# A change to a kernel

A Trainium2 kernel in raw Bass. Each change is traced through the code before it is run; then its result is given, and at the end why.

## The inputs

The reference program's inputs, by name, type and shape:

~~~text
x: float32 [8, 128, 512]
itok_B_1_7: int32 [8]
itok_Bx16_0_63: int32 [8, 16]
itok_B_207_1644: int32 [8]
L0_cond_weight: float32 [512, 512]
L0_cond_bias: float32 [512]
L0_cond_lora_a_weights: float32 [8, 16, 512]
L0_cond_lora_b_weights: float32 [8, 512, 16]
L0_cond_scaling_factors: float32 [8]
L0_attn_w_qkv: float32 [768, 512]
L0_attn_b_qkv: float32 [768]
L0_attn_w_dense: float32 [512, 512]
L0_attn_b_dense: float32 [512]
L0_cond2_Wq: float32 [4096, 512]
L0_cond2_Wk: float32 [1024, 512]
L0_cond2_Wv: float32 [1024, 512]
L0_cond2_Wo: float32 [512, 4096]
L0_cond2_q_norm_w: float32 [128]
L0_cond2_k_norm_w: float32 [128]
L0_cond2_k_cache: float32 [64, 32, 8, 128]
L0_cond2_v_cache: float32 [64, 32, 8, 128]
L0_ffn_W: float32 [512, 512]
L0_ffn_b: float32 [512]
L0_ffn_A: float32 [64, 512]
L0_ffn_B: float32 [512, 64]
L0_ffn_gate_w: float32 [4, 512]
L0_ffn_gate_b: float32 [4]
~~~

## The kernel

This version passes the check below. Parts that the changes do not touch are left out, as marked.

~~~python
from contextlib import ExitStack
import numpy as np
import concourse.bass as bass
from concourse import mybir
ALU = mybir.AluOpType
ACT = mybir.ActivationFunctionType
AX = mybir.AxisListType
F32 = mybir.dt.float32
F32R = mybir.dt.float32r
BF16 = mybir.dt.bfloat16
I32 = mybir.dt.int32
P = 128
B, S, D = 8, 128, 512
KT = D // P
H1, G1, D1 = 32, 8, 16
R1 = 16
C1 = 8
QKV1 = (H1 + 2 * G1) * D1
G, REP, HD = 8, 4, 128
PAGES, PSIZE, NPP = 64, 32, 16
L = PSIZE * NPP
LT = L // P
NT = LT + 1
# ... lines 24 to 29 stand in the diff
MAXR, NR = 64, 4
W3 = D + NR + MAXR
def wait(eng, sem, value):
    if isinstance(value, int) and value <= 0:
        return
    eng.wait_ge(sem, value)
def hold(eng):
    eng.nop(nofuse=True)
def wide(ap, n):
# ... lines 39 to 45 stand in the diff
        ps = ctx.enter_context(nc.psum_tensor("a_ps", [P, 8, 512], F32))
        SC, PT, CTX, M0, M1, M2 = (0, 1), (2, 3), 4, 5, 6, 7
        NQK = H1 + G1
        wc = sb("wc", [P, KT, D])
        wq = sb("wq", [P, KT, QKV1])
        wd = sb("wd", [P, KT, D])
        b_cond = sb("b_cond", [P, KT])
        b_qkv = sb("b_qkv", [P, QKV1])
        b_dense = sb("b_dense", [P, D])
        cos = sb("cos", [P, D1])
        sin = sb("sin", [P, D1])
# ... lines 57 to 63 stand in the diff
        xt = sb("xt", [P, KT, P])
        xin = sb("xin", [P, D])
        low = sb("low", [R1, P])
        yt = sb("yt", [P, KT, P])
        qkv = sb("qkv", [P, QKV1])
        rope_a = sb("rope_a", [P, NQK, D1])
# ... lines 70 to 76 stand in the diff
        mx = sb("mx", [P, H1])
# ... lines 78 to 92 stand in the diff
        qt_ps, kt_ps, qt_sb, bd_sb = sem("qt_ps"), sem("kt_ps"), sem("qt_sb"), sem("bd_sb")
# ... lines 94 to 109 stand in the diff
        rest = ((blocks, "blocks"), (causal, "causal"), (wd, "wd"), (b_dense, "b_dense"))
        load_tables, table_angles, table_products, table_sines = tables(nc, ctx, t, consts)
        @block.sync
        def _(sp):
            sp.dma_start(adapters[:], t["adapters"]).then_inc(ids_in, 16)
            sp.dma_start(pages[:], t["pages"]).then_inc(ids_in, 16)
            def load(b):
                wait(sp, yt_ps, b)
                wait(sp, low_sb, b)
                sp.dma_start(xt[:], t["xt"][:, :, bass.ds(b, 1), :].rearrange("p k b s -> p k (b s)")).then_inc(xt_in, 16)
                a = sp.value_load(adapters[0:1, bass.ds(b, 1)], min_val=0, max_val=7)
                sp.dma_start(la[:], t["la"][bass.ds(a, 1)].rearrange("a (k p) r -> p (a k) r", p=P)).then_inc(xt_in, 16)
                sp.dma_start(lb[:], t["lb"][bass.ds(a, 1)].rearrange("a r o -> (a r) o")).then_inc(xt_in, 16)
                sp.dma_start(ls[:], t["ls"][bass.ds(a, 1)].rearrange("a r o -> (a r) o")).then_inc(xt_in, 16)
            def load_in(b):
                wait(sp, xb_sb, b)
                sp.dma_start(xin[:], t["x"][bass.ds(b, 1)].rearrange("b s d -> (b s) d")).then_inc(xin_in, 16)
# ... lines 127 to 137 stand in the diff
                for dst, name in part:
                    sp.dma_start(dst[:], t[name]).then_inc(signal, 16)
# ... lines 140 to 154 stand in the diff
            def low_rank(a):
                pe.wait_ge(xt_in, 64 * (a + 1))
                wait(pe, xl_sb, a - 2)
                for k in range(KT):
# ... lines 159 to 164 stand in the diff
                    for k in range(KT):
                        pe.matmul(ps[:, M1, o * P:(o + 1) * P], wc[:, k, o * P:(o + 1) * P], xt[:, k],
# ... lines 167 to 178 stand in the diff
            def turn(a):
                pe.wait_ge(rope_done, a + 1)
                for k in range(KT):
                    mm = pe.transpose(ps[:, M1, k * P:(k + 1) * P], qr[:, k * P:(k + 1) * P], ident[:])
                mm.then_inc(qt_ps, 1)
                flat = kr[:].rearrange("p g j d -> p (g j d)")
                for k in range(KT):
                    mm = pe.transpose(ps[:, M2, k * P:(k + 1) * P], flat[:, k * P:(k + 1) * P], ident[:])
                mm.then_inc(kt_ps, 1)
            def scores(b, c):
                if c == 0:
                    pe.wait_ge(qt_sb, b + 1)
                if c % 2 == 0:
                    pe.wait_ge(bd_sb, KT * b + c // 2 + 1)
                wait(pe, masked, 8 * b + c - 1)
# ... lines 194 to 223 stand in the diff
                    mm = pe.matmul(ps[:, M0, :], cxt[:, k], wd[:, k], start=k == 0, stop=k == KT - 1)
                mm.then_inc(de_ps, 1)
            def turn_x1(d):
                pe.wait_ge(x1_sb, d + 1)
                for k in range(KT):
# ... lines 229 to 286 stand in the diff
                act.wait_ge(low_ps, a + 1)
# ... lines 288 to 295 stand in the diff
            def qt_out(a):
                act.wait_ge(qt_ps, a + 1)
                wait(act, sc_ps, 8 * a)
# ... lines 299 to 363 stand in the diff
                dve.tensor_tensor(qr[:], rope_a[:, 0:H1].rearrange("p h d -> p (h d)"),
                                  rope_b[:, 0:H1].rearrange("p h d -> p (h d)"), ALU.add)
                shape = [P, G1, 4, D1]
# ... lines 367 to 372 stand in the diff
                    dve.tensor_tensor(bd[:, k], over(ps[:, M2, k * P:(k + 1) * P], 8), wide(blocks[:], P), ALU.mult).then_inc(bd_sb, 1)
            def mask(b, c):
                dve.wait_ge(sc_ps, 8 * b + c + 1)
                wait(dve, exp_done, 8 * b + c - 1)
                hold(dve)
                for j in range(4):
                    h = 4 * c + j
                    op = dve.tensor_tensor_reduce(sm[:, c % 2, j], ps[:, SC[c % 2], j * P:(j + 1) * P], causal[:], 1.0, MASKED,
                                                  ALU.add, ALU.max, mx[:, h:h + 1])
                op.then_inc(masked, 1)
                dve.wait_ge(masked, 8 * b + c + 1)
# ... lines 384 to 456 stand in the diff
                pool.tensor_tensor(rope_a[:], qk, over(cos[:], NQK), ALU.mult)
# ... lines 458 to 481 stand in the diff
    sem = lambda n: ctx.enter_context(nc.semaphore("t_" + n))
    lens = sb("lens", [P, B], I32)
    lenf = sb("lenf", [P, B])
    key_row = sb("key_row", [P, NT * P])
    token = sb("token", [P, 1])
    inv = sb("inv", [P, HD // 2])
    norms = sb("norms", [P, 2, HD])
# ... lines 489 to 495 left out
    loaded, step, sines = sem("loaded"), sem("step"), sem("sines")
# ... lines 497 to 530 left out
    def table_sines(act):
        act.wait_ge(step, 9)
        act.activation(sine[:], angle[:], ACT.Sin).then_inc(sines, 1)
        act.activation(half_sine[:], angle[:], ACT.Sin, scale=0.5).then_inc(sines, 1)
    return load_tables, table_angles, table_products, table_sines
def phase2_consts(nc, ctx):
    sb = lambda n, s, d: ctx.enter_context(nc.sbuf_tensor(n, s, d))
    return (sb("mask_row", [P, B, NT * P], BF16),
            sb("cw", [P, B, 2, HD], F32), sb("sw", [P, B, 2, HD], F32))
class Item:
# ... lines 541 to 544 left out
        return Item(self.g, self.b + k)
    def before(self):
        if isinstance(self.n, int) and self.n == 0:
            return None
# ... lines 549 to 555 stand in the diff
        sem = lambda n: ctx.enter_context(nc.semaphore("b_" + n))
        ps = ctx.enter_context(nc.psum_tensor("b_ps", [P, 8, 512], F32))
        SC, PT, OT, SM, PJQ, PJK = 0, 2, 4, 5, 6, 7
        NK = NT * P
        CUT = NK // 2
        LEAD = 512 - CUT
        half = sb("half", [P, REP + 1])
        wo_h, wo_l = sb("wo_h", [P, REP, D], F32R), sb("wo_l", [P, REP, D], F32R)
        ck = sb("ck", [P, L])
# ... lines 565 to 574 left out
        sm = sb("sm", [P, 2, NK])
        pf = sb("pf", [P, 2, NK])
        mx, nb = sb("mx", [P, 2, REP]), sb("nb", [P, 2, REP])
        rs, ri = sb("rs", [P, 2, REP]), sb("ri", [P, 2, REP])
        p_h, p_l = sb("p_h", [P, NT, REP * P], F32R), sb("p_l", [P, NT, REP * P], F32R)
        o_h, o_l = sb("o_h", [P, REP * P], F32R), sb("o_l", [P, REP * P], F32R)
        const_sb = sem("const_sb")
        ck_in, cv_in = sem("ck_in"), sem("cv_in")
        wqh_sb, wql_sb, wkvh_sb, wkvl_sb = sem("wqh_sb"), sem("wql_sb"), sem("wkvh_sb"), sem("wkvl_sb")
        woh_sb, wol_sb = sem("woh_sb"), sem("wol_sb")
        k_ps, q_ps, qt_ps, kn_ps = sem("k_ps"), sem("q_ps"), sem("qt_ps"), sem("kn_ps")
        sc_ps, pt_ps, pv_ps, wo_ps = sem("sc_ps"), sem("pt_ps"), sem("pv_ps"), sem("wo_ps")
        qsq_sb, ksq_sb, vnh_sb, vnl_sb = sem("qsq_sb"), sem("ksq_sb"), sem("vnh_sb"), sem("vnl_sb")
        ms_sb, rstd_sb = sem("ms_sb"), sem("rstd_sb")
        qab_sb, qr_sb, kab_sb, kab2_sb, kr_sb = sem("qab_sb"), sem("qr_sb"), sem("kab_sb"), sem("kab2_sb"), sem("kr_sb")
        qth_sb, qtl_sb, kch_sb, kcl_sb = sem("qth_sb"), sem("qtl_sb"), sem("kch_sb"), sem("kcl_sb")
        knh_sb, knl_sb, vch_sb, vcl_sb = sem("knh_sb"), sem("knl_sb"), sem("vch_sb"), sem("vcl_sb")
        mx_sb, nb_sb, exp_sb, ri_sb, pn_sb = sem("mx_sb"), sem("nb_sb"), sem("exp_sb"), sem("ri_sb"), sem("pn_sb")
        ph_sb, pl_sb = sem("ph_sb"), sem("pl_sb")
        oh_sb, ol_sb, h_sb = sem("oh_sb"), sem("ol_sb"), sem("h_sb")
# ... lines 595 to 597 left out
        def slots(eng, slot):
# ... lines 599 to 601 left out
            def head(g):
                for b in range(B):
                    m = Item(g, b)
                    one, two = m.ahead(1), m.ahead(2)
# ... lines 606 to 617 left out
        def _(sp):
            def chunk(g, c):
                if c < KT:
                    wait(sp, wol_sb, KT * (g - 1) + c + 1)
                else:
                    wait(sp, wql_sb, KT * (g + 1))
                    wait(sp, wkvl_sb, g + 1)
                if isinstance(g, int) and g == G:
                    src = t["w3"][c:c + 1]
                else:
                    src = t["w2"][bass.ds(g, 1), c] if c < KT else t["wo2"][bass.ds(g, 1), c - KT]
                sp.dma_start(raw[:, c % KT, 0:src.shape[-1]], src.rearrange("g p n -> (g p) n")).then_inc(raw_in[c % KT], 16)
            def rows(m):
                wait(sp, kcl_sb, m.n)
                pages = kv_dram[m.b, m.g, :, 0:HD * PSIZE].rearrange("j (d s) -> d j s", d=HD)
                sp.dma_start(ck[:].rearrange("p (j s) -> p j s", s=PSIZE), pages).then_inc(ck_in, 16)
                wait(sp, vcl_sb, m.n)
                for q in range(LT):
# ... lines 636 to 643 stand in the diff
                if m and m.b == 7 and one:
                    for c in range(KT, 2 * KT):
                        chunk(m.g + 1, c)
                if not m and one:
                    for c in range(KT, 2 * KT):
                        chunk(0, c)
            slots(sp, slot)
        @block.tensor
        def _(pe):
# ... lines 653 to 656 left out
            def project(m, bank, cols, done):
                for k in range(KT):
                    if m.b == 0 and done is q_ps:
                        pe.wait_ge(wql_sb, KT * m.g + k + 1)
                    mm = three(ps[:, bank, 0:cols.stop - cols.start], (x1t_h[:, m.b, k], x1t_l[:, m.b, k]),
                               (w_h[:, k, cols], w_l[:, k, cols]), k == 0, k == KT - 1)
                mm.then_inc(done, 1)
            def project_q(m):
                wait(pe, qtl_sb, m.n)
                project(m, PJQ, slice(0, REP * HD), q_ps)
            def project_kv(m):
                wait(pe, knl_sb, m.n)
                if m.b == 0:
                    pe.wait_ge(wkvl_sb, m.g + 1)
                project(m, PJK, slice(REP * HD, QKV2), k_ps)
            def turn_q(m):
                pe.wait_ge(qr_sb, m.n + 1)
                for h in range(REP):
                    mm = pe.transpose(ps[:, PJQ, h * P:(h + 1) * P], ra[:, h], ident[:])
                mm.then_inc(qt_ps, 1)
            def turn_new(m):
                pe.wait_ge(kr_sb, m.n + 1)
                pe.transpose(ps[:, PJK, 0:P], ka[:], ident[:]).then_inc(kn_ps, 1)
            def scores(m, h):
# ... lines 681 to 687 left out
                for bank, place, keys in ((SC, slice(LEAD, 512), slice(0, CUT)), (SC + 1, slice(0, CUT), slice(CUT, NK))):
                    mm = three(ps[:, bank, place], (qt_h[:, k, q], qt_l[:, k, q]), (kt_h[:, k, keys], kt_l[:, k, keys]))
                mm.then_inc(sc_ps, 1)
            def turn_probs(m, h):
                pe.wait_ge(pn_sb, REP * m.n + h + 1)
                wait(pe, pl_sb, REP * m.n + h)
                for i in range(NT):
                    mm = pe.transpose(turned_row[:, i], pf[:, h % 2, i * P:(i + 1) * P], ident[:])
                mm.then_inc(pt_ps, 1)
# ... lines 697 to 799 left out
            def exponent(m, h):
                act.wait_ge(nb_sb, REP * m.n + h + 1)
                wait(act, pt_ps, REP * m.n + h - 1)
                act.activation(pf[:, h % 2], sm[:, h % 2], ACT.Exp, bias=nb[:, m.b % 2, h:h + 1],
                               scale=rstd[:, m.b % 4, h:h + 1], accum_out=rs[:, m.b % 2, h:h + 1]).then_inc(exp_sb, 1)
# ... lines 805 to 890 left out
            def invert(m, h):
                dve.wait_ge(exp_sb, REP * m.n + h + 1)
                k = m.b % 2
                dve.reciprocal(ri[:, k, h:h + 1], rs[:, k, h:h + 1]).then_inc(ri_sb, 1)
                dve.wait_ge(ri_sb, REP * m.n + h + 1)
                hold(dve)
                dve.tensor_scalar(pf[:, h % 2], pf[:, h % 2], ri[:, k, h:h + 1], None, ALU.mult).then_inc(pn_sb, 1)
# ... lines 898 to 1011 left out
def phase3(nc, t, ident, w_h, w_l, hacc, x1_dram, out):
    with ExitStack() as ctx:
        sb = lambda n, s, d=F32: ctx.enter_context(nc.sbuf_tensor("c_" + n, s, d))
        sem = lambda n: ctx.enter_context(nc.semaphore("c_" + n))
        ps = ctx.enter_context(nc.psum_tensor("c_ps", [P, 8, 512], F32))
        HT, F, GL, LO = (0, 1), (2, 3), (4, 5), (6, 7)
# ... lines 1018 to 1023 left out
        x1 = sb("x1", [P, B, D])
# ... lines 1025 to 1036 left out
        lowt_ps, lowt_sb, xb_sb, y_sb = sem("lowt_ps"), sem("lowt_sb"), sem("xb_sb"), sem("y_sb")
# ... lines 1038 to 1053 left out
            def turn(b):
                wait(pe, htl_sb, b - 1)
                for i in range(KT):
                    mm = pe.transpose(ps[:, HT[b % 2], i * P:(i + 1) * P], hacc[:, b, i * P:(i + 1) * P], ident[:])
                mm.then_inc(ht_ps, 1)
# ... lines 1059 to 1072 left out
            def low_rank(b):
                k = b % 2
                pe.wait_ge(low_sb, b + 1)
                wait(pe, lowt_sb, b - 1)
                pe.transpose(ps[0:MAXR, LO[k], 0:P], low[:, k], ident[:]).then_inc(lowt_ps, 1)
# ... lines 1078 to 1094 left out
        def _(act):
# ... lines 1096 to 1101 left out
            for b in range(B):
                act.wait_ge(lowt_ps, b + 1)
                act.activation(lowt[:, b % 2], ps[0:MAXR, LO[b % 2], 0:P], ACT.Copy).then_inc(lowt_sb, 1)
# ... lines 1105 to 1107 left out
        def _(dve):
# ... lines 1109 to 1113 left out
            for b in range(B):
                k = b % 2
                dve.wait_ge(gl_ps, b + 1)
                dve.tensor_tensor(sc[:, k], ps[:, GL[k], 0:NR], b_gate[:], ALU.add).then_inc(sc_sb, 1)
# ... lines 1118 to 1120 left out
                dve.scalar_tensor_tensor(out=weight[:, k], in0=sc[:, k], scalar=top[:, k:k + 1], in1=first[:],
                                         op0=ALU.is_ge, op1=ALU.mult).then_inc(weight_sb, 1)
# ... lines 1123 to 1126 left out
                dve.scalar_tensor_tensor(out=low[:, k], in0=most[:], scalar=expert[:, k:k + 1], in1=ps[:, GL[k], NR:NX],
                                         op0=ALU.is_ge, op1=ALU.mult).then_inc(low_sb, 1)
# ... lines 1129 to 1131 left out
                dve.wait_ge(xb_sb, b + 1)
                wait(dve, stored[k], 16 * (b // 2))
                dve.tensor_tensor(y[:, k], ps[:, F[k], :], x1[:, b], ALU.add).then_inc(y_sb, 1)
        @block.gpsimd
        def _(pool):
            pool.wait_ge(weights_in, 16 * len(weights))
            pool.wait_ge(x1_in, 16)
            for b in range(B):
                pool.tensor_tensor(x1[:, b], x1[:, b], b_ffn[:], ALU.add).then_inc(xb_sb, 1)
def build_program(nc, t, out):
    x1_dram = nc.dram_tensor("x1", [B, S, D], F32).ap()
    kv_dram = nc.dram_tensor("kv_of_batch", [B, G, NPP, 2 * HD * PSIZE], F32).ap()
    with ExitStack() as ctx:
# ... lines 1145 to 1161 stand in the diff
    arange = lambda n: np.arange(n, dtype=np.float32)
    t = {}
    t["x"] = f(i["x"])
    t["xt"] = f(i["x"].reshape(B, S, KT, P).transpose(3, 2, 0, 1))
    rows = lambda w: f(w.T.reshape(KT, P, w.shape[0]).transpose(1, 0, 2))
    t["wc"] = rows(i["L0_cond_weight"])
# ... lines 1168 to 1170 left out
    t["ls"] = f(np.broadcast_to(i["L0_cond_scaling_factors"].reshape(8, 1, 1), (8, R1, 1)))
    t["adapters"] = f(i["itok_B_1_7"].reshape(1, B))
    t["pages"] = f(i["itok_Bx16_0_63"].reshape(1, B * NPP))
    def by_kind(w):
        w = w.reshape(G1, 6, D1, *w.shape[1:])
        return np.concatenate([w[:, 0:4].reshape(H1 * D1, *w.shape[3:]), w[:, 4].reshape(G1 * D1, *w.shape[3:]),
# ... lines 1177 to 1183 stand in the diff
    t["sin"] = f(np.concatenate([-np.sin(freqs), np.sin(freqs)], 1).astype(np.float32))
    t["causal"] = np.where(np.tri(S, dtype=bool), np.float32(0), np.float32(MASKED))
    t["blocks"] = np.kron(np.eye(8, dtype=np.float32), np.ones((D1, 1), np.float32))
    t["ident"] = np.eye(P, dtype=np.float32)
    heads = lambda w, n: w.reshape(G, n * HD, D)
    w2 = np.concatenate([heads(i["L0_cond2_Wq"], REP), heads(i["L0_cond2_Wk"], 1), heads(i["L0_cond2_Wv"], 1)], 1)
# ... lines 1190 to 1204 left out
    turned = i["L0_cond2_k_cache"].transpose(0, 2, 3, 1).reshape(PAGES, G, HD * PSIZE)
    values = i["L0_cond2_v_cache"].transpose(0, 2, 1, 3).reshape(PAGES, G, PSIZE * HD)
# ... lines 1207 to 1219 left out
~~~

## The check

Each version is built for the chip and then run in the instruction-level simulator with its race detector on. The run must end, and the outputs must be finite and agree with the reference within bounds. A version can fail by a data race, a semaphore race, a deadlock, NaN or inf, wrong values, a read of memory that it has not written, or a refusal by the build. The simulator fills memory that was never written with NaN and refuses most reads of bytes that still belong to an earlier tile.

## Change 1, to the kernel above

~~~diff
--- before.py
+++ after.py
@@ -24,6 +24,7 @@
 QKV2 = (REP + 2) * HD
 SCALE2 = 1.0 / float(np.sqrt(HD))
 EPS = 1e-6
+EARLY = 6
 MASKED = -1e30
 TWO_PI = (6.28125, 0.0019350051879882812, 3.019916050e-07)
 RANKS = (8, 16, 32, 64)
@@ -39,7 +40,10 @@
     return ap.unsqueeze(2).broadcast_to([ap.shape[0], ap.shape[1], n])
 def over(ap, n):
     return ap.unsqueeze(1).broadcast_to([ap.shape[0], n, ap.shape[1]])
-def phase1(nc, t, x1t_h, x1t_l, ident, consts, raw, raw_in, x1_dram, kv_dram):
+def gather(sp, t, pages, kv_dram, gathered, n):
+    page = sp.value_load(pages[0:1, n:n + 1], min_val=0, max_val=PAGES - 1)
+    sp.dma_start(kv_dram[n // NPP, :, n % NPP], t["kv"][bass.ds(page, 1)].rearrange("a g n -> (a g) n")).then_inc(gathered, 16)
+def phase1(nc, t, x1t_h, x1t_l, ident, consts, raw, raw_in, x1_dram, kv_dram, pages, gathered):
     with ExitStack() as ctx:
         sb = lambda n, s, d=F32: ctx.enter_context(nc.sbuf_tensor("a_" + n, s, d))
         sem = lambda n: ctx.enter_context(nc.semaphore("a_" + n))
@@ -57,7 +61,6 @@
         causal = sb("causal", [P, P])
         blocks = sb("blocks", [P, 8])
         adapters = sb("adapters", [1, B], I32)
-        pages = sb("pages", [1, B * NPP], I32)
         la = sb("la", [P, KT, R1])
         lb = sb("lb", [R1, D])
         ls = sb("ls", [R1, 1])
@@ -70,7 +73,7 @@
         rope_b = sb("rope_b", [P, NQK, D1])
         qr = sb("qr", [P, D])
         kr = sb("kr", [P, G1, 4, D1])
-        v = sb("v", [P, G1, D1])
+        vz = sb("vz", [P, G1, 2, D1])
         qt = sb("qt", [P, KT, P])
         bd = sb("bd", [P, KT, 8, P])
         sm = sb("sm", [P, 2, 4, P])
@@ -78,15 +81,13 @@
         nb = sb("nb", [P, H1])
         rs = sb("rs", [P, H1])
         ri = sb("ri", [P, H1])
-        pr = sb("pr", [P, 2, 4, P])
-        pt = sb("pt", [P, 2, 4, P])
-        cx = sb("cx", [P, D])
+        pr = sb("pr", [P, 4, 4, P])
+        pt = sb("pt", [P, 8, 4, P])
         cxt = sb("cxt", [P, KT, P])
-        xb = sb("xb", [P, D])
+        xb = sb("xb", [P, 2, D])
         x1 = sb("x1", [P, D])
         cond_in, qkv_in, rest_in, ids_in = sem("cond_in"), sem("qkv_in"), sem("rest_in"), sem("ids_in")
         xt_in, xin_in = sem("xt_in"), sem("xin_in")
-        gathered = sem("gathered")
         low_ps, low_sb, yt_ps, yt_sb = sem("low_ps"), sem("low_sb"), sem("yt_ps"), sem("yt_sb")
         q_ps, kv_ps, qkv_sb = sem("q_ps"), sem("kv_ps"), sem("qkv_sb")
         rope_ab, rope_done, v_sb = sem("rope_ab"), sem("rope_done"), sem("v_sb")
@@ -94,16 +95,14 @@
         sc_ps, masked, bias_sb, exp_done = sem("sc_ps"), sem("masked"), sem("bias_sb"), sem("exp_done")
         pt_ps, pv_done = sem("pt_ps"), sem("pv_done")
         pt_sb = [sem("pt_sb_dve"), sem("pt_sb_act")]
-        ri_sb, cx_sb, cxt_ps, cxt_sb = sem("ri_sb"), sem("cx_sb"), sem("cxt_ps"), sem("cxt_sb")
+        ri_sb, pn_sb, cxt_sb, zero_sb = sem("ri_sb"), sem("pn_sb"), sem("cxt_sb"), sem("zero_sb")
         de_ps, xb_sb, x1_sb, x1_out = sem("de_ps"), sem("xb_sb"), sem("x1_sb"), sem("x1_out")
         xt_ps, xh_sb, xl_sb = sem("xt_ps"), sem("xh_sb"), sem("xl_sb")
-        def slots(eng, slot):
-            for b in range(B):
+        def slots(slot):
+            for b in range(-2, B + 1):
                 slot(b)
-        def has_next(b):
-            return not (isinstance(b, int) and b == B - 1)
-        def has_last(b):
-            return not (isinstance(b, int) and b == 0)
+        def inside(b):
+            return 0 <= b < B
         block = ctx.enter_context(nc.Block())
         cond_weights = ((wc, "wc"), (b_cond, "b_cond"))
         qkv_weights = ((wq, "wq"), (b_qkv, "b_qkv"), (cos, "cos"), (sin, "sin"), (ident, "ident"))
@@ -127,11 +126,6 @@
             def store(b):
                 sp.wait_ge(x1_sb, b + 1)
                 sp.dma_start(x1_dram[bass.ds(b, 1)].rearrange("b s d -> (b s) d"), x1[:]).then_inc(x1_out, 16)
-            def gather(b):
-                for j in range(NPP):
-                    page = sp.value_load(pages[0:1, bass.ds(b * NPP + j, 1)], min_val=0, max_val=PAGES - 1)
-                    sp.dma_start(kv_dram[bass.ds(b, 1), :, j].rearrange("b g n -> (b g) n"),
-                                 t["kv"][bass.ds(page, 1)].rearrange("a g n -> (a g) n")).then_inc(gathered, 16)
             sp.wait_ge(ids_in, 32)
             load(0)
             for part, signal in ((cond_weights, cond_in), (qkv_weights, qkv_in), (rest, rest_in)):
@@ -140,15 +134,18 @@
             for c in range(KT):
                 sp.dma_start(raw[:, c], t["w2"][0, c]).then_inc(raw_in[c], 16)
             def slot(b):
-                if has_next(b):
-                    load(b + 1)
-                load_in(b)
-                gather(b)
-                if has_last(b):
-                    store(b - 1)
-            slots(sp, slot)
+                if inside(b - 2):
+                    store(b - 2)
+                if inside(b):
+                    load_in(b)
+                if inside(b + 2) and b > -2:
+                    load(b + 2)
+                if inside(b):
+                    for n in range(b * 2 * EARLY, (b + 1) * 2 * EARLY):
+                        gather(sp, t, pages, kv_dram, gathered, n)
+            slots(slot)
             store(B - 1)
-            sp.wait_ge(gathered, 16 * B * NPP)
+            sp.wait_ge(gathered, 16 * EARLY * NPP)
             sp.wait_ge(x1_out, 16 * B)
         @block.tensor
         def _(pe):
@@ -159,6 +156,8 @@
                     mm = pe.matmul(ps[0:R1, M0, 0:P], la[:, k], xt[:, k], start=k == 0, stop=k == KT - 1)
                 mm.then_inc(low_ps, 1)
             def cond(a):
+                if a == 0:
+                    pe.wait_ge(cond_in, 16 * len(cond_weights))
                 pe.wait_ge(low_sb, a + 1)
                 wait(pe, qt_sb, a)
                 for o in range(KT):
@@ -167,12 +166,16 @@
                                   start=k == 0, stop=False)
                     mm = pe.matmul(ps[:, M1, o * P:(o + 1) * P], lb[:, o * P:(o + 1) * P], low[:], start=False, stop=True)
                 mm.then_inc(yt_ps, 1)
-            def project(a):
+            def project_q(a):
                 pe.wait_ge(yt_sb, a + 1)
-                wait(pe, cxt_sb, a - 1)
+                wait(pe, bd_sb, KT * a)
                 for k in range(KT):
                     mm = pe.matmul(ps[:, M2, :], yt[:, k], wq[:, k, 0:D], start=k == 0, stop=k == KT - 1)
                 mm.then_inc(q_ps, 1)
+            def project_kv(a):
+                if a == 0:
+                    pe.wait_ge(qkv_in, 16 * len(qkv_weights))
+                pe.wait_ge(yt_sb, a + 1)
                 for k in range(KT):
                     mm = pe.matmul(ps[:, M1, 0:QKV1 - D], yt[:, k], wq[:, k, D:], start=k == 0, stop=k == KT - 1)
                 mm.then_inc(kv_ps, 1)
@@ -194,30 +197,28 @@
                 pe.matmul(ps[:, SC[c % 2], :], qt[:, c // 2], bd[:, c // 2, 4 * (c % 2):4 * (c % 2) + 4].rearrange("p j s -> p (j s)"),
                           start=True, stop=True).then_inc(sc_ps, 1)
             def turn_probs(b, c):
-                pe.wait_ge(exp_done, 8 * b + c + 1)
+                pe.wait_ge(pn_sb, 8 * b + c + 1)
                 n = 4 * b + c // 2
                 wait(pe, pt_sb[c % 2], n)
                 for j in range(4):
-                    mm = pe.transpose(ps[:, PT[c % 2], j * P:(j + 1) * P], pr[:, c % 2, j], ident[:])
+                    mm = pe.transpose(ps[:, PT[c % 2], j * P:(j + 1) * P], pr[:, c % 4, j], ident[:])
                 mm.then_inc(pt_ps, 1)
-            def context(b, c):
-                if c == 0:
-                    wait(pe, cx_sb, b)
+            def context(b, half):
+                if half == 0:
+                    wait(pe, cxt_sb, b)
                     pe.wait_ge(v_sb, b + 1)
-                pe.wait_ge(pt_sb[c % 2], 4 * b + c // 2 + 1)
-                for j in range(4):
-                    h = 4 * c + j
-                    mm = pe.matmul(ps[:, CTX, h * D1:(h + 1) * D1], pt[:, c % 2, j], v[:, c], start=True, stop=True)
+                for odd in range(2):
+                    pe.wait_ge(pt_sb[odd], 4 * b + 2 * (half + 1))
+                for k in range(4):
+                    c = 4 * half + k
+                    mm = pe.matmul(ps[32 * k:32 * k + 32, CTX, :], vz[:, c].rearrange("p t d -> p (t d)"),
+                                   pt[:, c].rearrange("p j s -> p (j s)"), start=half == 0, stop=half == 1)
                 mm.then_inc(pv_done, 1)
-            def turn_context(d):
-                pe.wait_ge(cx_sb, d + 1)
-                wait(pe, bd_sb, KT * (d + 2 if has_next(d) else d + 1))
-                for k in range(KT):
-                    mm = pe.transpose(ps[:, M2, k * P:(k + 1) * P], cx[:, k * P:(k + 1) * P], ident[:])
-                mm.then_inc(cxt_ps, 1)
             def dense(d):
+                if d == 0:
+                    pe.wait_ge(rest_in, 16 * len(rest))
                 pe.wait_ge(cxt_sb, d + 1)
-                if has_next(d + 1) and has_next(d):
+                if inside(d + 2):
                     pe.wait_ge(low_sb, d + 3)
                 wait(pe, xl_sb, d)
                 for k in range(KT):
@@ -229,58 +230,49 @@
                     mm = pe.transpose(ps[:, M0, k * P:(k + 1) * P], x1[:, k * P:(k + 1) * P], ident[:])
                 mm.then_inc(xt_ps, 1)
             def slot(b):
-                nxt, last = has_next(b), has_last(b)
-                scores(b, 0)
-                if last:
-                    context(b - 1, 7)
-                if nxt:
-                    low_rank(b + 1)
-                scores(b, 1)
-                if nxt:
+                if inside(b + 1):
                     cond(b + 1)
-                if last:
-                    turn_context(b - 1)
-                turn_probs(b, 0)
-                scores(b, 2)
-                turn_probs(b, 1)
-                scores(b, 3)
-                if last:
+                if inside(b):
+                    scores(b, 2)
+                    scores(b, 3)
+                if inside(b - 1):
+                    turn_probs(b - 1, 6)
+                    turn_probs(b - 1, 7)
+                if inside(b):
+                    scores(b, 4)
+                if inside(b + 1):
+                    project_kv(b + 1)
+                if inside(b - 1):
+                    context(b - 1, 1)
+                if inside(b):
+                    turn_probs(b, 0)
+                if inside(b + 1):
+                    project_q(b + 1)
+                if inside(b):
+                    turn_probs(b, 1)
+                    scores(b, 5)
+                    turn_probs(b, 2)
+                if inside(b - 1):
                     dense(b - 1)
-                context(b, 0)
-                turn_probs(b, 2)
-                context(b, 1)
-                scores(b, 4)
-                if nxt:
-                    project(b + 1)
-                turn_probs(b, 3)
-                context(b, 2)
-                scores(b, 5)
-                turn_probs(b, 4)
-                context(b, 3)
-                if last:
+                if inside(b):
+                    turn_probs(b, 3)
+                    scores(b, 6)
+                    scores(b, 7)
+                    turn_probs(b, 4)
+                if inside(b - 1):
                     turn_x1(b - 1)
-                scores(b, 6)
-                turn_probs(b, 5)
-                context(b, 4)
-                scores(b, 7)
-                if nxt:
+                if inside(b + 1):
                     turn(b + 1)
-                turn_probs(b, 6)
-                context(b, 5)
-                context(b, 6)
-                turn_probs(b, 7)
-            low_rank(0)
-            pe.wait_ge(cond_in, 16 * len(cond_weights))
-            cond(0)
-            pe.wait_ge(qkv_in, 16 * len(qkv_weights))
-            project(0)
-            turn(0)
-            pe.wait_ge(rest_in, 16 * len(rest))
-            slots(pe, slot)
-            context(B - 1, 7)
-            turn_context(B - 1)
-            dense(B - 1)
-            turn_x1(B - 1)
+                if inside(b):
+                    context(b, 0)
+                if inside(b + 2):
+                    low_rank(b + 2)
+                if inside(b):
+                    turn_probs(b, 5)
+                if inside(b + 1):
+                    scores(b + 1, 0)
+                    scores(b + 1, 1)
+            slots(slot)
         @block.scalar
         def _(act):
             def low_out(a):
@@ -288,8 +280,11 @@
                 wait(act, yt_ps, a)
                 act.activation(low[:], ps[0:R1, M0, 0:P], ACT.Copy, scale=ls[:, 0:1]).then_inc(low_sb, 1)
             def y_out(a):
+                if a == 0:
+                    act.wait_ge(cond_in, 16 * len(cond_weights))
                 act.wait_ge(yt_ps, a + 1)
                 wait(act, kv_ps, a)
+                wait(act, q_ps, a)
                 for o in range(KT):
                     op = act.activation(yt[:, o], ps[:, M1, o * P:(o + 1) * P], ACT.Identity, bias=b_cond[:, o:o + 1])
                 op.then_inc(yt_sb, 1)
@@ -299,65 +294,70 @@
                 act.activation(qt[:].rearrange("p k s -> p (k s)"), ps[:, M1, :], ACT.Copy).then_inc(qt_sb, 1)
             def exponent(b, c):
                 act.wait_ge(bias_sb, 8 * b + c + 1)
-                wait(act, pt_ps, 8 * b + c - 1)
+                wait(act, pt_ps, 8 * b + c - 3)
                 for j in range(4):
                     h = 4 * c + j
-                    op = act.activation(pr[:, c % 2, j], sm[:, c % 2, j], ACT.Exp, bias=nb[:, h:h + 1],
+                    op = act.activation(pr[:, c % 4, j], sm[:, c % 2, j], ACT.Exp, bias=nb[:, h:h + 1],
                                         scale=1.0 / D1, accum_out=rs[:, h:h + 1])
                 op.then_inc(exp_done, 1)
             def probs_out(b, c):
                 act.wait_ge(pt_ps, 8 * b + c + 1)
-                wait(act, pv_done, 8 * b + c - 1)
-                act.activation(pt[:, c % 2].rearrange("p j s -> p (j s)"), ps[:, PT[c % 2], :], ACT.Copy).then_inc(pt_sb[1], 1)
+                wait(act, pv_done, 2 * b + c // 4 - 1)
+                act.activation(pt[:, c].rearrange("p j s -> p (j s)"), ps[:, PT[c % 2], :], ACT.Copy).then_inc(pt_sb[1], 1)
             def context_out(d):
-                act.wait_ge(cxt_ps, d + 1)
+                act.wait_ge(pv_done, 2 * (d + 1))
                 wait(act, de_ps, d)
-                act.activation(cxt[:].rearrange("p k s -> p (k s)"), ps[:, M2, :], ACT.Copy).then_inc(cxt_sb, 1)
+                act.activation(cxt[:].rearrange("p k s -> p (k s)"), ps[:, CTX, :], ACT.Copy).then_inc(cxt_sb, 1)
             def x1_high(d):
                 act.wait_ge(xt_ps, d + 1)
                 act.activation(x1t_h[:, bass.ds(d, 1)].rearrange("p b k s -> p (b k s)"), ps[:, M0, :], ACT.Copy).then_inc(xh_sb, 1)
             def slot(b):
-                nxt, last = has_next(b), has_last(b)
-                if nxt:
-                    low_out(b + 1)
-                exponent(b, 0)
-                exponent(b, 1)
-                if nxt:
+                if inside(b - 1):
+                    probs_out(b - 1, 5)
+                if inside(b):
+                    exponent(b, 0)
+                    exponent(b, 1)
+                if inside(b + 1):
                     y_out(b + 1)
-                if last:
+                if inside(b - 1):
+                    probs_out(b - 1, 7)
+                if inside(b):
+                    exponent(b, 2)
+                    exponent(b, 3)
+                    exponent(b, 4)
+                if inside(b - 1):
                     context_out(b - 1)
-                exponent(b, 2)
-                probs_out(b, 1)
-                exponent(b, 3)
-                exponent(b, 4)
-                probs_out(b, 3)
-                exponent(b, 5)
-                if last:
+                if inside(b):
+                    exponent(b, 5)
+                    probs_out(b, 1)
+                    probs_out(b, 3)
+                if inside(b - 1):
                     x1_high(b - 1)
-                exponent(b, 6)
-                probs_out(b, 5)
-                if nxt:
+                if inside(b):
+                    exponent(b, 6)
+                if b == -1:
+                    table_sines(act)
+                if inside(b + 1):
                     qt_out(b + 1)
-                exponent(b, 7)
-                probs_out(b, 7)
+                if inside(b):
+                    exponent(b, 7)
+                if inside(b + 2):
+                    low_out(b + 2)
             load_tables(act)
-            low_out(0)
-            act.wait_ge(cond_in, 16 * len(cond_weights))
-            y_out(0)
-            table_sines(act)
-            qt_out(0)
-            slots(act, slot)
-            context_out(B - 1)
-            x1_high(B - 1)
+            slots(slot)
         @block.vector
         def _(dve):
-            def qkv_out(a):
+            def kv_out(a):
+                if a == 0:
+                    dve.wait_ge(qkv_in, 16 * len(qkv_weights))
+                dve.wait_ge(kv_ps, a + 1)
+                wait(dve, rope_ab, a)
+                wait(dve, v_sb, a)
+                dve.tensor_tensor(qkv[:, D:], ps[:, M1, 0:QKV1 - D], b_qkv[:, D:], ALU.add).then_inc(qkv_sb, 1)
+            def q_out(a):
                 dve.wait_ge(q_ps, a + 1)
                 wait(dve, rope_ab, a)
-                wait(dve, v_sb, a)
-                dve.tensor_tensor(qkv[:, 0:D], ps[:, M2, :], b_qkv[:, 0:D], ALU.add)
-                dve.wait_ge(kv_ps, a + 1)
-                dve.tensor_tensor(qkv[:, D:], ps[:, M1, 0:QKV1 - D], b_qkv[:, D:], ALU.add).then_inc(qkv_sb, 1)
+                dve.tensor_tensor(qkv[:, 0:D], ps[:, M2, :], b_qkv[:, 0:D], ALU.add).then_inc(qkv_sb, 1)
             def rope_sum(a):
                 dve.wait_ge(rope_ab, a + 1)
                 wait(dve, kt_ps, a)
@@ -367,6 +367,8 @@
                 dve.tensor_tensor(kr[:], rope_a[:, H1:].unsqueeze(2).broadcast_to(shape),
                                   rope_b[:, H1:].unsqueeze(2).broadcast_to(shape), ALU.add).then_inc(rope_done, 1)
             def keys_out(a, parts):
+                if a == 0:
+                    dve.wait_ge(rest_in, 16 * len(rest))
                 dve.wait_ge(kt_ps, a + 1)
                 wait(dve, sc_ps, 8 * a)
                 for k in parts:
@@ -384,73 +386,69 @@
                 dve.tensor_scalar(nb[:, 4 * c:4 * c + 4], mx[:, 4 * c:4 * c + 4], -1.0 / D1, None, ALU.mult).then_inc(bias_sb, 1)
             def probs_out(b, c):
                 dve.wait_ge(pt_ps, 8 * b + c + 1)
-                wait(dve, pv_done, 8 * b + c - 1)
-                dve.tensor_copy(pt[:, c % 2].rearrange("p j s -> p (j s)"), ps[:, PT[c % 2], :]).then_inc(pt_sb[0], 1)
-            def invert(b):
-                dve.wait_ge(exp_done, 8 * (b + 1))
-                wait(dve, cx_sb, b)
-                dve.reciprocal(ri[:], rs[:]).then_inc(ri_sb, 1)
-            def normalize(b):
-                dve.wait_ge(ri_sb, b + 1)
-                dve.wait_ge(pv_done, 8 * (b + 1))
-                wait(dve, cxt_ps, b)
-                dve.tensor_tensor(cx[:].rearrange("p (h d) -> p h d", d=D1), ps[:, CTX, :].rearrange("p (h d) -> p h d", d=D1),
-                                  wide(ri[:], D1), ALU.mult).then_inc(cx_sb, 1)
+                wait(dve, pv_done, 2 * b + c // 4 - 1)
+                dve.tensor_copy(pt[:, c].rearrange("p j s -> p (j s)"), ps[:, PT[c % 2], :]).then_inc(pt_sb[0], 1)
+            def invert(b, c):
+                dve.wait_ge(exp_done, 8 * b + c + 1)
+                heads = slice(4 * c, 4 * c + 4)
+                dve.reciprocal(ri[:, heads], rs[:, heads]).then_inc(ri_sb, 1)
             def residual(d):
                 dve.wait_ge(de_ps, d + 1)
                 dve.wait_ge(xb_sb, d + 1)
                 wait(dve, xt_ps, d)
                 wait(dve, x1_out, 16 * d)
-                dve.tensor_tensor(x1[:], ps[:, M0, :], xb[:], ALU.add).then_inc(x1_sb, 1)
+                dve.tensor_tensor(x1[:], ps[:, M0, :], xb[:, d % 2], ALU.add).then_inc(x1_sb, 1)
             def x1_rest(d):
                 dve.wait_ge(xh_sb, d + 1)
                 dve.tensor_tensor(x1t_l[:, bass.ds(d, 1)].rearrange("p b k s -> p (b k s)"), ps[:, M0, :],
                                   x1t_h[:, bass.ds(d, 1)].rearrange("p b k s -> p (b k s)"), ALU.subtract).then_inc(xl_sb, 1)
             def slot(b):
-                nxt, last = has_next(b), has_last(b)
-                mask(b, 0)
-                if last:
-                    normalize(b - 1)
-                mask(b, 1)
-                probs_out(b, 0)
-                mask(b, 2)
-                mask(b, 3)
-                if last:
+                if inside(b):
+                    probs_out(b, 0)
+                if inside(b + 1):
+                    kv_out(b + 1)
+                    q_out(b + 1)
+                if inside(b):
+                    invert(b, 4)
+                    mask(b, 5)
+                    probs_out(b, 2)
+                    invert(b, 5)
+                if inside(b + 1):
+                    rope_sum(b + 1)
+                if inside(b - 1):
                     residual(b - 1)
-                probs_out(b, 2)
-                mask(b, 4)
-                if not last:
+                if inside(b):
+                    mask(b, 6)
+                    mask(b, 7)
+                if b == 0:
                     table_products(dve)
-                if nxt:
-                    qkv_out(b + 1)
-                mask(b, 5)
-                probs_out(b, 4)
-                mask(b, 6)
-                if nxt:
-                    rope_sum(b + 1)
-                mask(b, 7)
-                if nxt:
-                    keys_out(b + 1, range(1))
-                probs_out(b, 6)
-                if nxt:
-                    keys_out(b + 1, range(1, KT))
-                if last:
+                if inside(b - 1):
                     x1_rest(b - 1)
-                invert(b)
+                if inside(b + 1):
+                    keys_out(b + 1, range(KT))
+                    mask(b + 1, 0)
+                if inside(b):
+                    probs_out(b, 4)
+                    invert(b, 6)
+                    invert(b, 7)
+                if inside(b + 1):
+                    mask(b + 1, 1)
+                    mask(b + 1, 2)
+                    invert(b + 1, 0)
+                    mask(b + 1, 3)
+                if inside(b):
+                    probs_out(b, 6)
+                if inside(b + 1):
+                    invert(b + 1, 1)
+                    mask(b + 1, 4)
+                    invert(b + 1, 2)
+                    invert(b + 1, 3)
             table_angles(dve)
-            dve.wait_ge(qkv_in, 16 * len(qkv_weights))
-            qkv_out(0)
-            rope_sum(0)
-            dve.wait_ge(rest_in, 16 * len(rest))
-            keys_out(0, range(KT))
-            slots(dve, slot)
-            normalize(B - 1)
-            residual(B - 1)
-            x1_rest(B - 1)
+            slots(slot)
         @block.gpsimd
         def _(pool):
             def rope(a):
-                pool.wait_ge(qkv_sb, a + 1)
+                pool.wait_ge(qkv_sb, 2 * (a + 1))
                 wait(pool, rope_done, a)
                 qk = qkv[:, 0:NQK * D1].rearrange("p (h d) -> p h d", d=D1)
                 half = D1 // 2
@@ -458,24 +456,41 @@
                 pool.tensor_tensor(rope_b[:, :, 0:half], qk[:, :, half:], over(sin[:, 0:half], NQK), ALU.mult)
                 pool.tensor_tensor(rope_b[:, :, half:], qk[:, :, 0:half], over(sin[:, half:], NQK), ALU.mult).then_inc(rope_ab, 1)
             def values(a):
-                pool.wait_ge(qkv_sb, a + 1)
-                wait(pool, pv_done, 8 * a)
-                hold(pool)
-                pool.tensor_copy(v[:].rearrange("p g d -> p (g d)"), qkv[:, NQK * D1:]).then_inc(v_sb, 1)
+                pool.wait_ge(qkv_sb, 2 * (a + 1))
+                wait(pool, pv_done, 2 * a)
+                half = G1 // 2
+                rows = qkv[:, NQK * D1:].rearrange("p (g d) -> p g d", d=D1)
+                for k in range(2):
+                    op = pool.tensor_copy(vz[:, k * half:(k + 1) * half, k], rows[:, k * half:(k + 1) * half])
+                op.then_inc(v_sb, 1)
+            def normalize(b, c):
+                pool.wait_ge(ri_sb, 8 * b + c + 1)
+                pool.tensor_tensor(pr[:, c % 4], pr[:, c % 4], wide(ri[:, 4 * c:4 * c + 4], P), ALU.mult).then_inc(pn_sb, 1)
             def with_bias(b):
+                if b == 0:
+                    pool.wait_ge(rest_in, 16 * len(rest))
                 pool.wait_ge(xin_in, 16 * (b + 1))
-                wait(pool, x1_sb, b)
-                pool.tensor_tensor(xb[:], xin[:], b_dense[:], ALU.add).then_inc(xb_sb, 1)
+                wait(pool, x1_sb, b - 1)
+                pool.tensor_tensor(xb[:, b % 2], xin[:], b_dense[:], ALU.add).then_inc(xb_sb, 1)
             def slot(b):
-                with_bias(b)
-                if has_next(b):
+                if inside(b + 1):
                     rope(b + 1)
+                if inside(b):
+                    for c in range(4, 8):
+                        normalize(b, c)
+                if inside(b + 1):
+                    normalize(b + 1, 0)
+                    normalize(b + 1, 1)
+                if inside(b):
+                    with_bias(b)
+                if inside(b + 1):
                     values(b + 1)
+                    normalize(b + 1, 2)
+                    normalize(b + 1, 3)
+            pool.memset(vz[:], 0.0).then_inc(zero_sb, 1)
+            pool.wait_ge(zero_sb, 1)
             pool.wait_ge(qkv_in, 16 * len(qkv_weights))
-            rope(0)
-            values(0)
-            pool.wait_ge(rest_in, 16 * len(rest))
-            slots(pool, slot)
+            slots(slot)
 def tables(nc, ctx, t, consts):
     mask_row, cw, sw = consts
     sb = lambda n, s, d=F32: ctx.enter_context(nc.sbuf_tensor("t_" + n, s, d))
@@ -549,7 +564,7 @@
         return Item(self.g, self.b - 1) if self.b else Item(self.g - 1, B - 1)
     def exists(self):
         return not (isinstance(self.g, int) and self.g >= G)
-def phase2(nc, t, x1t_h, x1t_l, ident, consts, raw, raw_in, w_h, w_l, hacc, kv_dram):
+def phase2(nc, t, x1t_h, x1t_l, ident, consts, raw, raw_in, w_h, w_l, hacc, kv_dram, pages, gathered):
     mask_row, cw, sw = consts
     with ExitStack() as ctx:
         sb = lambda n, s, d=F32: ctx.enter_context(nc.sbuf_tensor("b_" + n, s, d))
@@ -636,8 +651,14 @@
                     rows_of = kv_dram[m.b, m.g, :, HD * PSIZE:].rearrange("(t q) (s d) -> q s t d", q=LT, d=HD)[q]
                     sp.dma_start(cv[q * PSIZE:(q + 1) * PSIZE], rows_of).then_inc(cv_in, 16)
             def slot(m, one, two, last):
+                if two and two.g == 0:
+                    wait(sp, gathered, 16 * NPP * (two.b + 1))
                 if two:
                     rows(two)
+                if two and two.g == 0 and two.b < 4:
+                    count = (B - EARLY) * NPP // 4
+                    for n in range(EARLY * NPP + two.b * count, EARLY * NPP + (two.b + 1) * count):
+                        gather(sp, t, pages, kv_dram, gathered, n)
                 if m and m.b == 3:
                     for c in range(KT):
                         chunk(m.g + 1, c)
@@ -1145,17 +1166,19 @@
         sb = lambda n, s, d=F32: ctx.enter_context(nc.sbuf_tensor(n, s, d))
         ident = sb("ident", [P, P])
         raw = sb("raw", [P, KT, QKV2])
+        pages = sb("pages", [1, B * NPP], I32)
+        gathered = ctx.enter_context(nc.semaphore("gathered"))
         raw_in = [ctx.enter_context(nc.semaphore(f"raw_in{c}")) for c in range(KT)]
         with ExitStack() as inner:
             sb2 = lambda n, s, d: inner.enter_context(nc.sbuf_tensor(n, s, d))
             x1t_h = sb2("x1t_h", [P, B, KT, P], F32R)
             x1t_l = sb2("x1t_l", [P, B, KT, P], F32R)
             consts = phase2_consts(nc, inner)
-            phase1(nc, t, x1t_h, x1t_l, ident, consts, raw, raw_in, x1_dram, kv_dram)
+            phase1(nc, t, x1t_h, x1t_l, ident, consts, raw, raw_in, x1_dram, kv_dram, pages, gathered)
             hacc = sb2("hacc", [P, B, D], F32)
             w_h = sb2("w_h", [P, KT, QKV2], F32R)
             w_l = sb2("w_l", [P, KT, QKV2], F32R)
-            phase2(nc, t, x1t_h, x1t_l, ident, consts, raw, raw_in, w_h, w_l, hacc, kv_dram)
+            phase2(nc, t, x1t_h, x1t_l, ident, consts, raw, raw_in, w_h, w_l, hacc, kv_dram, pages, gathered)
             phase3(nc, t, ident, w_h, w_l, hacc, x1_dram, out)
 def host_arrays(**i):
     f = lambda a: np.ascontiguousarray(a)
@@ -1177,7 +1200,8 @@
                                w[:, 5].reshape(G1 * D1, *w.shape[3:])])
     t["wq"] = rows(by_kind(i["L0_attn_w_qkv"]))
     t["b_qkv"] = f(np.broadcast_to(by_kind(i["L0_attn_b_qkv"]), (P, QKV1)))
-    t["wd"] = rows(i["L0_attn_w_dense"])
+    turned = i["L0_attn_w_dense"].T.reshape(2, 4, 4, D1, D)
+    t["wd"] = f(turned.transpose(1, 0, 3, 2, 4).reshape(P, 4, D))
     t["b_dense"] = f(np.broadcast_to(i["L0_attn_b_dense"], (P, D)))
     freqs = np.outer(arange(S), np.float32(1.0) / np.float32(1000000.0) ** (np.arange(0, D1, 2, dtype=np.float32) / np.float32(D1)))
     t["cos"] = f(np.concatenate([np.cos(freqs), np.cos(freqs)], 1).astype(np.float32))
~~~

### Trace

1. Hunks in order:
- `EARLY = 6` is added. `gather` becomes a module function; `pages` and `gathered` move from phase 1 to `build_program`.
- `v` becomes `vz` [P,8,2,16]; `pr` goes from 2 to 4 slots, `pt` from 2 to 8, `xb` from 1 to 2; `cx` goes.
- Semaphores: `cx_sb` and `cxt_ps` go; `pn_sb` and `zero_sb` come. Slots run from -2 to 8.
- SP: stores move to `b - 2`, loads to `b + 2`, with 12 gathers per slot.
- PE: projection is split; probabilities are normalized before the transpose; `context` runs in two halves, accumulating in four quadrants of bank CTX.
- ACT, DVE and Pool queues are reordered. `qkv_sb` counts 2 per item, `pv_done` 2 per item.
- Phase 2 SP waits on `gathered` and issues the last 32 gathers. The host permutes `wd`.

2. Context layout. For c = 4·half+k, `vz[:, c]` has 32 columns, with values in t = half and zeros in the other 16. Output row 32k+16t+d, column block j, is head 4(4t+k)+j. The host reshape (t,k,j,d,D), transposed to (k,t,d,j,D), gives the same rows, with j as the dense contraction block. The values match.

3. Does accumulation in one bank survive four starts? `start=half == 0` writes rows 0-31, 32-63, 64-95 and 96-127. The Trainium skill's PSUM page puts the zero region at bank × written quadrant, so each start clears only its own bits. All 512 columns are covered, and half 1 adds. Each output starts on a legal column tile.

4. Zeros in `vz`: the memset raises `zero_sb`, and Pool waits `zero_sb, 1` before any `values`. Each `values` rewrites only the occupied half, after `pv_done >= 2*a`; both context halves of item a-1 are then done. PE sees it through `v_sb`.

5. Prologue. At b=-2 PE runs `low_rank(0)` and ACT runs `low_out(0)`. At b=-1, `cond(0)` waits for `cond_in`, `project_kv(0)` for `qkv_in`, then come `project_q(0)`, `turn(0)`, `low_rank(1)`, `scores(0,0)` and `scores(0,1)`. SP `load(1)` needs `yt_ps 1` and `low_sb 1`, both from item 0. DVE waits `rest_in` in `keys_out(0)` before it reads `blocks` or `causal`. Pool waits it before `b_dense`, and PE before `wd`. The moved input waits cover each first read.

6. Middle trip b=3, looking for a cycle. `scores(3,2)` needs `mask(3,0)`; `scores(3,4)` needs `mask(3,2)`, which needs `exponent(3,0)`, which needs `turn_probs(2,4)`. ACT `probs_out(2,7)` needs `turn_probs(2,7)`, which follows `scores(3,3)` and needs only `mask(3,1)`. `context(2,1)` then needs DVE `probs_out(2,6)`, after `mask(3,3)` and `exponent(3,1)`; all are earlier. `values(3)` waits `pv_done 6`, made by that context, and `kv_out(4)` waits `v_sb 4`. `turn_probs(3,0)` needs `normalize(3,0)`, queued before `values(3)`. `dense(2)` needs `low_sb 5` from `low_out(4)` at the end of ACT slot 2. `scores(4,0)` needs `qt_out(4)` and `keys_out(4)`, whose `sc_ps 32` comes from `scores(3,7)`. No cycle appears.

7. Slot reuse. `exponent(b,c)` waits `pt_ps 8b+c-3`: c=5 needs `turn_probs(b,1)`, the same `pr` slot. `pt[:,c]` waits `pv_done 2b-1` for c<4 and `2b` for c≥4, exactly the half that read it. `rs` and `ri` are re-used after the chain `ri_sb`, `pn_sb`, `pt_ps`. CTX is overwritten after `cxt_sb b`.

8. Other banks. M1: `cond` waits `qt_sb`, the kv projection waits `yt_sb`, and `turn` waits `rope_done`, which follows both qkv reads. M2: `project_q` waits `bd_sb`. M0: `dense(d)` waits `low_sb d+3` and `xl_sb d`; `low_rank(a)` waits `xl_sb a-2`. `yt` is guarded by both `kv_ps` and `q_ps`. `xb[:, b % 2]` waits `x1_sb b-1`, the residual of b-2.

9. Last trip b=8: PE runs `turn_probs(7,6)` and `(7,7)`, `context(7,1)`, `dense(7)`, `turn_x1(7)`; ACT has probs 5 and 7, the context and x1; DVE has residual and rest. `residual(7)` waits `x1_out 112`, supplied by `store(6)` in the same SP slot. `store(7)` follows. The counts close.

10. Space: phase 1 grows by 4096 (`pr`), 12288 (`pt`) and 512 (`vz`) bytes; `xb` and `cx` offset each other. Phase 2 gains 512 bytes for `pages`. The full totals cannot be formed from the printed lines; the printed phase 1 tensors leave room.

11. Gathers in phase 1: 8 slots × 12 = 96 DMAs, ending at `gathered` = 1536. `sp.wait_ge(gathered, 16 * EARLY * NPP)` is 1536, the full total, so nothing is ambiguous there.

12. Gathers in phase 2: `count = 2*16//4 = 8`. After rows for `two.b` = 0, 1, 2, 3 come n = 96-103, 104-111, 112-119, 120-127. Waits for two.b = 0..5 are 256..1536, already guaranteed by step 11. For two.b = 6 the wait is 16·16·7 = 1792, meant for pages 96-111. By then all 32 late gathers have been issued, up to 2048.

13. Does anything hold gathers 112-127 until 96-111 have landed? Between them SP waits only on `gathered` at 768 and 1024, both already met, and on `kcl_sb`, `vcl_sb` and chunk waits. Those order consumption of `ck`, `cv` and weights; none of them is a wait for the new gathers' counts. Issue order on SP is not completion order: the DMA page says completion on an issuing engine is not FIFO, and that two in-flight DMAs sharing one semaphore can fill each other's count.

14. With numbers: each gather has 8 rows outermost (`a g` = 8), so by that page's rule k = 8 at most, and the sequencer posts the other 8 at once. 32 gathers post 256 immediately: 1536 + 256 = 1792. So a count of 1792 does not by itself show that gathers 96-111 have landed. For b=7 the wait is 2048, the full total, which is sound.

15. Can this site be unreachable? The `slots` lines of phase 2 are left out, but two.g == 0 with b = 0..7 is what the change relies on to fetch items 6 and 7. Elsewhere partial waits such as `xt_in 64(a+1)` have their next load held by `yt_ps`; here no such line exists.

16. Weighing: the attention reordering closes at each edge traced. The one fault is the partial wait 1792 on `gathered` with 32 DMAs outstanding, which increments of gathers 112-127 can meet in place of 96-111. A semaphore race is the forecast; the doubt is whether the detector treats equal DMAs of one queue as ordered.

Verdict before the run: it fails with a semaphore race (chance of passing: 27 in 100).

### Result

The version failed with a semaphore race.

~~~text
SemaphoreRace: SP (I-5174) waits for semaphore $100 gathered >= 1792, which can be met by SP (I-4678) (incremented it to 1552), SP (I-4692) (incremented it to 1568), SP (I-4706) (incremented it to 1584), SP (I-4720) (incremented it to 1600), SP (I-4734) (incremented it to 1616), SP (I-4748) (incremented it to 1632), SP (I-4762) (incremented it to 1648), SP (I-4776) (incremented it to 1664), SP (I-4798) (incremented it to 1680), SP (I-4812) (incremented it to 1696), SP (I-4826) (incremented it to 1712), SP (I-4840) (incremented it to 1728), SP (I-4854) (incremented it to 1744), SP (I-4868) (incremented it to 1760), SP (I-4882) (incremented it to 1776), SP (I-4896) (incremented it to 1792) and also by SP (I-4930) (incremented it to 1808), SP (I-4944) (incremented it to 1824), SP (I-4958) (incremented it to 1840), SP (I-4972) (incremented it to 1856), SP (I-4986) (incremented it to 1872), S
~~~

## Trying a fix

Steps 12 to 14 found this fault. Wait I-5174 for `gathered >= 1792` is the one for `two.b` = 6. The message counts gathers I-4678 to I-4896 (1552 to 1792) toward it, and I-4930 onward (1808 and up) can stand in for them. The list is cut after 1872.

~~~diff
--- before.py
+++ after.py
@@ -653,5 +653,5 @@
             def slot(m, one, two, last):
                 if two and two.g == 0:
-                    wait(sp, gathered, 16 * NPP * (two.b + 1))
+                    wait(sp, gathered, 16 * NPP * (two.b + 1 if two.b < EARLY else B))
                 if two:
                     rows(two)
~~~

Items 6 and 7 now both wait for 2048, the sum of all 128 gathers, so no increment is left to stand in for another. The last late gather is issued in the slot with `two.b` = 3, before either wait, so no deadlock follows. The waits up to 1536 are met before any late gather is issued. No storage or increment changes. The remaining risk is a fault in left-out phase 2 lines that this message hid. Chance of passing: 88 in 100.

The patched version passed the check.

The run confirms that waiting for 2048 clears the race and that no second fault lay behind it in the simulator; the patched version was not run on a chip. The patch cures the fault. `rows` for item 6 now also waits for the pages of item 7, which it does not read. A wait for 1792 placed before gather 112 is issued, or a second semaphore for the last 16 gathers, would also remove the race; neither was run. The split into early and late gathers stays. The printed code shows no other place to mend.

## Why change 1 failed

The deciding rule is on the Trainium skill's DMA page: DMAs in flight on one semaphore can fill each other's count, and issue order is not completion order. Before the change, phase 1 ended with `sp.wait_ge(gathered, 16 * B * NPP)`, a wait for every gather, so no page was in flight when phase 2 first read `kv_dram`.

The trace in hindsight. Steps 12 to 14 decided it, and their numbers recount: 8 gathers per slot, and 8 early increments from each of 32 DMAs, 256 in all.

Step 6 is false where it says `turn_probs(2,7)` "needs only `mask(3,1)`": it also waits `pn_sb` >= 24 and `pt_sb[1]` >= 11. Both come from earlier work, so its finding stands.

Step 15 rested on the left-out lines of `slots`, and the end of step 10 on a partial space view. The message settles that the partial wait is reached and that the checker does not take the increments of these gathers, all of one queue, as landing in order at this wait, the doubt of step 16. The pass of the patched version bears out, in the simulator, that the phase 1 reordering closes.

To carry over. When a change splits DMAs into batches on one semaphore, check at each partial wait that an earlier wait does not already guarantee whether some uncounted DMA on that semaphore is ordered neither after the wait nor after the completion of the DMAs that the wait counts. If there is one, count it in the wait, hold back its issue, or give its batch a semaphore of its own.
